# A change to a kernel

A Trainium2 kernel in raw Bass. Each change is traced through the code before it is run; then its result is given, and at the end why.

## The inputs

The reference program's inputs, by name, type and shape:

~~~text
L0_attn_x: float32 [4, 512, 256]
L0_attn_wq: float32 [256, 256]
L0_attn_wk: float32 [64, 256]
L0_attn_wv: float32 [64, 256]
L0_attn_wo: float32 [256, 256]
L0_ffn_SU_ug: float32 [256]
L0_ffn_SU_dp: float32 [1024]
L0_ffn_Wscale_ug: float32 [2048]
L0_ffn_Wscale_dp: float32 [256]
L0_ffn_W_up: float32 [1024, 256]
L0_ffn_W_gate: float32 [1024, 256]
L0_ffn_W_down: float32 [256, 1024]
L1_attn_weight_qkv: float32 [768, 256]
L1_attn_weight_out: float32 [256, 256]
L1_ffn_gate_weight: float32 [64, 256]
L1_ffn_e_score_correction_bias: float32 [64]
L1_ffn_gate_proj: float32 [64, 176, 256]
L1_ffn_up_proj: float32 [64, 176, 256]
L1_ffn_down_proj: float32 [64, 256, 176]
~~~

## The kernel

This version passes the check below. Parts that the changes do not touch are left out, as marked.

~~~python
import numpy as np
from contextlib import ExitStack
import concourse.bass as bass
from concourse import mybir
F32 = mybir.dt.float32
BF16 = mybir.dt.bfloat16
FP16 = mybir.dt.float16
U32 = mybir.dt.uint32
I32 = mybir.dt.int32
ALU = mybir.AluOpType
ACT = mybir.ActivationFunctionType
AX = mybir.AxisListType
P = 128
B, T, D = 4, 512, 256
TOK = B * T
NT = TOK // P
TPB = T // P
KD = D // P
EPS = 1e-5
H0, HKV, HD = 32, 8, 8
REP = H0 // HKV
QK = H0 * HD + HKV * HD
QKV = QK + HKV * HD
SCALE0 = HD ** -0.5
NP_ = 3
# ... lines 26 to 30 left out
NI0 = INTER0 // P
H1, DH1 = 16, 16
SCALE1 = DH1 ** -0.5
NE, TOPK, NG, TOPG = 64, 8, 8, 4
# ... lines 35 to 41 left out
NLOAD = NBLK + 4
# ... lines 43 to 50 left out
def sbuf(ctx, nc, name, shape, dt=F32):
    return ctx.enter_context(nc.sbuf_tensor(name, shape, dt))
def psum(ctx, nc, name, shape, dt=F32):
    return ctx.enter_context(nc.psum_tensor(name, shape, dt))
def sems(ctx, nc, *names):
    return [ctx.enter_context(nc.semaphore(n)) for n in names]
def prime(eng, *semaphores):
    for s in semaphores:
        eng.sem_inc(s, 1)
def apart(eng, sem):
    eng.sem_inc(sem, 1)
class Chain:
    def __init__(self, eng, sem):
        self.eng, self.sem, self.base, self.n = eng, sem, 0, 0
    def did(self, ins):
        ins.then_inc(self.sem, 1)
        self.n += 1
    def last(self):
        self.eng.wait_ge(self.sem, self.base + self.n)
    def step(self, ins):
        self.did(ins)
        self.last()
    def enter(self, i, per):
        self.start = self.n
        self.base = i * per
    def leave(self, count, per):
        assert self.n - self.start == per, (self.n - self.start, per)
        self.base, self.n = 0, self.start + count * per
def layer0(nc, t, x_sb, yn):
    ctx = ExitStack()
    with ctx:
# ... lines 82 to 91 stand in the diff
        causal = sbuf(ctx, nc, "a_causal", [P, P], BF16)
        mask = sbuf(ctx, nc, "a_mask", [P, T])
        w_qkv = sbuf(ctx, nc, "a_w_qkv", [P, KD, QKV])
# ... lines 95 to 103 stand in the diff
        mv = sbuf(ctx, nc, "a_mv", [P, NT, 2])
        var = sbuf(ctx, nc, "a_var", [P, NT])
        std = sbuf(ctx, nc, "a_std", [P, NT])
        rstd = sbuf(ctx, nc, "a_rstd", [P, NT])
        xnT = sbuf(ctx, nc, "a_xnT", [P, NX, KD, HALF])
        qk = sbuf(ctx, nc, "a_qk", [P, 2, QK])
# ... lines 110 to 117 stand in the diff
        qT = sbuf(ctx, nc, "a_qT", [RQ, NQ, HKV, T], BF16)
        kT = sbuf(ctx, nc, "a_kT", [RQ, 2, HKV, T], BF16)
        masked = sbuf(ctx, nc, "a_masked", [P, 2, T], BF16)
        headmax = sbuf(ctx, nc, "a_headmax", [P, 2, HKV, TPB])
        negmaxT = sbuf(ctx, nc, "a_negmaxT", [HKV * TPB, P])
        m_rest = sbuf(ctx, nc, "a_m_rest", [HKV * TPB, P])
        m_parts = sbuf(ctx, nc, "a_m_parts", [HKV * TPB, 2, NP_, P], BF16)
        probs = sbuf(ctx, nc, "a_probs", [P, HKV, 1280])
        y_raw = sbuf(ctx, nc, "a_y_raw", [P, T])
        rden = sbuf(ctx, nc, "a_rden", [P, TPB, 4])
        spare = probs[:, :, :].rearrange("p g c -> p (g c)")
        w_raw = spare[:, 0:4096].rearrange("p (k m i) -> p k m i", k=KD, m=2)
        wd_raw = spare[:, 4096:6144].rearrange("p (j d) -> p j d", d=D)
# ... lines 131 to 136 stand in the diff
        ps_t = psum(ctx, nc, "a_ps_t", [P, TPB, P])
        ps_f = psum(ctx, nc, "a_ps_f", [P, 512])
        ps_r = psum(ctx, nc, "a_ps_r", [P, 512])
        ps_parts = ps_r[:, :].bitcast(BF16).rearrange("p (m c) -> p m c", c=P)
        ps_h = (ps_f[:, :], ps_t[:, :, :].rearrange("p a c -> p (a c)"))
        (id_in, const_in, mask_in, ones_in, had_in, wgu_in, wd_in, wqkv_in, scale_in, dve_step, pool_step,
         had_ready, had_copied, down_had, down_copied, w_ready, v_clear, var_ready, std_ready, rstd_ready,
# ... lines 144 to 157 stand in the diff
        k_loaded = sems(ctx, nc, "a_k_loaded0", "a_k_loaded1")
        block = ctx.enter_context(nc.Block())
        UNITS = [[(0, 0)], [(3, 0), (1, P)], [(2, 0)]]
# ... lines 161 to 168 stand in the diff
        def parts_at(s):
            f = (s - 2) // 8 + EARLY - 1
            return f if s % 8 == 2 and f < NT else None
# ... lines 172 to 184 stand in the diff
            def store(f):
# ... lines 186 to 214 stand in the diff
                    sp.dma_start(qT[MROW + p:MROW + p + 1, n % NQ].rearrange("p g s -> p (g s)"),
# ... lines 216 to 222 stand in the diff
                if n:
                    load_maximum(n - 1)
                if n + TPB < NT:
# ... lines 226 to 238 stand in the diff
            q3 = qk[:, f % 2, :].rearrange("p (h c) -> p h c", c=HD)
            q4 = qk[:, f % 2, :].rearrange("p (h c r) -> p h c r", c=HD // 2, r=2)
            b4 = rot_b[:, :].rearrange("p (h c r) -> p h c r", c=HD // 2, r=2)
            cos = rope[:, f % TPB, 0:1, :].to_broadcast([P, QK // HD, HD])
            sin = rope[:, f % TPB, 1:2, :].rearrange("p a (c r) -> p a c r", r=2)
            ch.did(E.tensor_tensor(rot[:, :].rearrange("p (h c) -> p h c", c=HD), q3, cos, ALU.mult))
            for r in range(2):
                ch.did(E.tensor_tensor(b4[:, :, :, r], q4[:, :, :, 1 - r],
                                       sin[:, :, :, r].to_broadcast([P, QK // HD, HD // 2]), ALU.mult))
            ch.last()
# ... lines 249 to 297 stand in the diff
                    pool.wait_ge(m_in, (n - 1) * NP_ * 16)
                mp = m_parts[:, n % 2]
                nc.gpsimd.tensor_copy(mp[:, 0, :], negmaxT[:, :]).then_inc(m_split, 1)
                pool.wait_ge(m_split, n * NP_ + 1)
                nc.gpsimd.tensor_tensor(m_rest[:, :], negmaxT[:, :], mp[:, 0, :], ALU.subtract)\
                  .then_inc(m_rested, 1)
                pool.wait_ge(m_rested, n + 1)
                nc.gpsimd.tensor_copy(mp[:, 1, :], m_rest[:, :]).then_inc(m_split, 1)
                pool.wait_ge(m_split, n * NP_ + 2)
# ... lines 307 to 314 stand in the diff
                    split(n - 1)
                if f + 1 < NT:
                    normalize_x(nc.gpsimd, f + 1, xn_pool)
                if f < NT:
# ... lines 319 to 343 stand in the diff
                if n >= NX:
                    act.wait_ge(gu_ready, (n - NX + 1) * NI0)
                ps = ps_s[:, f % 2, 0:D] if f < EARLY else ps_r[:, 0:D]
                nc.scalar.activation(xnT[:, n % NX, :, f % 2 * P:(f % 2 + 1) * P],
                                     ps.rearrange("p (k c) -> p k c", k=KD), ACT.Copy).then_inc(xT_copied, 1)
            def copy_qkv(f):
                act.wait_ge(qkv_ready, f + 1)
                if f >= 2:
                    act.wait_ge(*rotated(f - 2))
                if f // TPB >= NV:
                    act.wait_ge(pv_done, (f // TPB - NV + 1) * 8)
                ps = ps_e[:, f % 2, :] if f < EARLY else ps_r[:, :]
                nc.scalar.activation(qk[:, f % 2, :], ps[:, 0:QK], ACT.Copy).then_inc(qkv_copied, 1)
                nc.scalar.activation(v_pad[:, f % (NV * TPB), :, 0:HD],
                                     ps[:, QK:QKV].rearrange("p (g d) -> p g d", d=HD),
                                     ACT.Copy).then_inc(qkv_copied, 1)
            def copy_parts(f):
                act.wait_ge(partsT_ready, f + 1)
# ... lines 362 to 384 stand in the diff
                nc.scalar.activation(w_gu[:, m, w, h * 512:(h + 1) * 512], ps_h[c % 2], ACT.Copy,
# ... lines 386 to 391 stand in the diff
                act.wait_ge(gu_ready, n * NI0 + i + 1)
                if n * NI0 + i >= 2:
                    act.wait_ge(h_ready, n * NI0 + i - 1)
                nc.scalar.activation(th[:, i % 2, :], ps_f[:, 0:HALF], ACT.Tanh,
                                     scale=half_g[:, i:i + 1]).then_inc(th_ready, 1)
            act.wait_ge(half_ready, 1)
            for s in range(END):
# ... lines 399 to 402 left out
                if y is not None:
                    act.wait_ge(pv_done, y + 1)
                    if y:
                        act.wait_ge(yT_ready, y)
                    nc.scalar.activation(y_raw[:, :], ps_y[:, :], ACT.Copy).then_inc(y_copied, 1)
                i = s - LAG
                if 0 <= i < HEADS:
# ... lines 410 to 416 stand in the diff
                        nc.scalar.activation(probs[:, i % HKV, UCOL[u]:UCOL[u + 1]],
                                             ps_e[:, (i * 3 + u) % 2, 0:w],
                                             ACT.Exp, scale=SCALE0).then_inc(exp_done, 1)
                f = front_at(s, 1)
# ... lines 421 to 429 left out
        def _(dve):
            V = nc.vector
            ch = Chain(dve, dve_step)
            def statistics(b0, b1):
                for f in range(b0 * TPB, b1 * TPB):
                    if f % TPB == 0:
                        dve.wait_ge(x_in[f // TPB], 16)
                    ch.did(V.bn_stats(stats[:, f, :], x_sb[:, f, :]))
                ch.last()
                for f in range(b0 * TPB, b1 * TPB):
                    ch.did(V.bn_aggr(mv[:, f, :], stats[:, f, :]))
                ch.last()
                s = slice(b0 * TPB, b1 * TPB)
                V.tensor_scalar(var[:, s], mv[:, s, 1], EPS, None, ALU.add).then_inc(var_ready, 1)
            def invert(b0, b1, n):
                s = slice(b0 * TPB, b1 * TPB)
# ... lines 446 to 468 stand in the diff
                if n >= 2:
                    dve.wait_ge(max_done, n - 1)
                for q, c in MUNITS[u]:
                    w = (q + 1) * P
# ... lines 473 to 476 left out
            def normalize(y):
                dve.wait_ge(yT_ready, y + 1)
                y4 = ps_t[:, :, :].rearrange("p a (j c) -> p a j c", c=VW)
                V.reciprocal(rden[:, :, :], y4[:, :, :, HD]).then_inc(den_ready, 1)
                dve.wait_ge(den_ready, y + 1)
# ... lines 482 to 484 left out
                V.tensor_tensor(o[:, :, G, :, h, :], y4[:, :, :, 0:HD],
                                rden[:, :, :].rearrange("p a (j c) -> p a j c", c=1)
                                .to_broadcast([P, TPB, 4, HD]), ALU.mult).then_inc(norm_done, 1)
            def gate(n, i):
                dve.wait_ge(th_ready, n * NI0 + i + 1)
                V.scalar_tensor_tensor(th[:, i % 2, :], th[:, i % 2, :], 1.0, ps_f[:, 0:HALF],
                                       ALU.add, ALU.mult).then_inc(g_ready, 1)
                if n and i == 0:
                    dve.wait_ge(down_ready, n * 2)
                dve.wait_ge(g_ready, n * NI0 + i + 1)
                V.scalar_tensor_tensor(hT[:, i, :], ps_f[:, HALF:2 * HALF], half_gu[:, i:i + 1],
                                       th[:, i % 2, :], ALU.mult, ALU.mult).then_inc(h_ready, 1)
            def add(n, i):
                f = n * 2 + i
                dve.wait_ge(down_ready, f + 1)
                V.tensor_tensor(x_sb[:, f, :], x_sb[:, f, :], ps_f[:, 0:D], ALU.add).then_inc(added, 1)
            for s in range(END):
# ... lines 502 to 504 left out
                if s % HKV == 1 and s > HKV and s // HKV <= STEPS:
                    n = s // HKV - 1
                    dve.wait_ge(mT_ready, n + 1)
                    if n:
                        dve.wait_ge(m_split, n * NP_)
# ... lines 510 to 514 left out
                if n is not None:
                    if c < NI0:
                        gate(n, c)
                    elif c % 2:
                        add(n, (c - NI0) // 2)
# ... lines 520 to 534 stand in the diff
                ps = ps_s[:, f % 2, :] if f < EARLY else ps_r[:, :]
                for k in range(KD):
                    ins = nc.tensor.transpose(ps[:, k * P:(k + 1) * P], yn[:, f, k * P:(k + 1) * P],
                                              ident[:, :])
                ins.then_inc(xT_ready, 1)
            def project(f):
# ... lines 541 to 545 left out
                    pe.wait_ge(staged, f)
                ps = ps_e[:, f % 2, :] if f < EARLY else ps_r[:, :]
                for k in range(KD):
                    ins = nc.tensor.matmul(ps[:, 0:QKV], xnT[:, f // 2 % NX, k, f % 2 * P:(f % 2 + 1) * P],
# ... lines 550 to 577 stand in the diff
            pe.wait_ge(wd_in, 16)
            wd = wd_raw.rearrange("p (c a) d -> p c (a d)", c=4)
            for c in range(4):
                if c >= 2:
                    pe.wait_ge(down_copied, c - 1)
                nc.tensor.matmul(ps_h[c % 2], had[:, 2, :], wd[:, c, :], start=True, stop=True)\
                  .then_inc(down_had, 1)
            pe.wait_ge(wgu_in, 32)
            pe.wait_ge(const_in, 48)
            for c in range(8):
                m, w, h = c // 4, c // 2 % 2, c % 2
                if c < 2:
                    pe.wait_ge(down_copied, 3 + c)
# ... lines 591 to 600 left out
            project(TPB)
            pe.wait_ge(ones_in, 32)
            def max_scores(i, u):
                n, g = divmod(i, HKV)
                b = n // REP
                if g == 0 and u == 0:
                    pe.wait_ge(q_loaded[n % NQ], (n // NQ + 1) * 9 * 16)
                    if n % REP == 0:
                        pe.wait_ge(k_loaded[b % 2], (b // 2 + 1) * 9 * 16)
                x = i * 3 + u
                if x >= 2:
                    pe.wait_ge(max_done, x - 1)
                else:
                    pe.wait_ge(xT_copied, EARLY)
# ... lines 615 to 620 left out
            def key_scores(i, u):
                n, g = divmod(i, HKV)
                b = n // REP
                if g == 0 and u == 0:
                    pe.wait_ge(m_in, (n + 1) * NP_ * 16)
# ... lines 626 to 628 left out
                else:
                    pe.wait_ge(qkv_copied, EARLY * 2)
# ... lines 631 to 636 left out
                ins.then_inc(st_ready, 1)
            def values(y, u):
                n, G = divmod(y, 2)
                b = n // REP
                if u == 0:
                    if y:
                        pe.wait_ge(y_copied, y)
# ... lines 644 to 653 left out
            def transpose_y(y):
                pe.wait_ge(y_copied, y + 1)
                if y:
                    pe.wait_ge(norm_done, y)
# ... lines 658 to 661 left out
                ins.then_inc(yT_ready, 1)
            def transpose_max(n):
                pe.wait_ge(max_done, (n + 1) * HKV * 3)
# ... lines 665 to 667 left out
                if y > 0:
                    pe.wait_ge(norm_done, min(y, 2 * STEPS))
                if n:
                    pe.wait_ge(neg_ready, n)
                nc.tensor.transpose(ps_t[0:HKV * TPB, 0, :],
                                    headmax[:, n % 2].rearrange("p g a -> p (g a)"),
                                    ident[:, :]).then_inc(mT_ready, 1)
            def gate_up(n, i):
                if n * NI0 + i:
                    pe.wait_ge(h_ready, n * NI0 + i)
# ... lines 678 to 688 left out
            def down(n, i, part):
                f = n * 2 + i
                if part == 0:
                    pe.wait_ge(h_ready, (n + 1) * NI0)
# ... lines 693 to 699 stand in the diff
                if part:
                    ins.then_inc(down_ready, 1)
            for s in range(END):
# ... lines 703 to 737 left out
def layer1_front(nc, t, x_sb, yn, xT, logits):
    ctx = ExitStack()
    with ctx:
        ident = sbuf(ctx, nc, "c_ident", [P, P])
# ... lines 742 to 747 left out
        var = sbuf(ctx, nc, "c_var", [P, NT])
        std = sbuf(ctx, nc, "c_std", [P, NT])
# ... lines 750 to 754 left out
        (w_in, step, yT_ready, yT_copied, o_ready, x_added, var_ready, std_ready, rstd_ready, xn_ready,
         xn_stored, xT_ready, xT_copied, r_ready, r_copied) = sems(
# ... lines 757 to 761 left out
        def _(sp):
            sp.dma_start(ident[:, :], t["ident"]).then_inc(w_in, 16)
# ... lines 764 to 770 left out
        def _(pool):
            for n in range(NT):
                pool.wait_ge(rstd_ready, n // TPB + 1)
                nc.gpsimd.tensor_scalar(xn[:, n, :], x_sb[:, n, :], mv[:, n, 0:1], rstd[:, n:n + 1],
                                        ALU.subtract, ALU.mult).then_inc(xn_ready, 1)
        @block.scalar
        def _(act):
            def copy_yT(n):
                act.wait_ge(yT_ready, n + 1)
                if n >= 2:
                    act.wait_ge(o_ready, n - 1)
                nc.scalar.activation(yT[:, n % 2, :], ps_yT[:, n % 2, 0:D], ACT.Copy).then_inc(yT_copied, 1)
            def root(b):
                act.wait_ge(var_ready, b + 1)
                nc.scalar.activation(std[:, b * TPB:(b + 1) * TPB], var[:, b * TPB:(b + 1) * TPB],
                                     ACT.Sqrt).then_inc(std_ready, 1)
            def copy_xT(n):
                act.wait_ge(xT_ready, n + 1)
                nc.scalar.activation(xT[:, n, :], ps_xT[:, n % 2, 0:D], ACT.Copy).then_inc(xT_copied, 1)
            def copy_r(n):
                act.wait_ge(r_ready, n + 1)
                nc.scalar.activation(logits[:, n, :], ps_r[:, n % 2, 0:NE], ACT.Copy).then_inc(r_copied, 1)
# ... lines 793 to 806 left out
        def _(dve):
            ch = Chain(dve, step)
            V = nc.vector
            for b in range(B):
# ... lines 811 to 825 left out
                V.tensor_scalar(var[:, s], mv[:, s, 1], EPS, None, ALU.add).then_inc(var_ready, 1)
                dve.wait_ge(std_ready, b + 1)
                V.reciprocal(rstd[:, s], std[:, s]).then_inc(rstd_ready, 1)
        @block.tensor
        def _(pe):
            pe.wait_ge(w_in, 48)
            def transpose_y(n):
# ... lines 833 to 837 left out
                ins.then_inc(yT_ready, 1)
# ... lines 839 to 875 left out
def layer1_routing(nc, t, logits, xT, qkv1, block_expert, expert_f, inv, dst, last):
    ctx = ExitStack()
    with ctx:
        NOH, POOL = 10, 5
        w_qkv = sbuf(ctx, nc, "d_w_qkv", [P, KD, 3 * D])
# ... lines 881 to 895 left out
        row = sbuf(ctx, nc, "d_row", [P, NLOAD])
# ... lines 897 to 940 left out
        def _(sp):
# ... lines 942 to 956 left out
            sp.dma_start(t["blocks"].rearrange("(c p) -> p c", p=P), be_i[:, :],
                         allow_slow_non_contiguous=True).then_inc(be_out, 16)
            sp.dma_start(t["blocks_f"].rearrange("(c p) -> p c", p=P), be[:, :],
                         allow_slow_non_contiguous=True).then_inc(be_out, 16)
# ... lines 961 to 968 left out
        def _(pool):
# ... lines 970 to 975 left out
        def _(act):
# ... lines 977 to 982 left out
        def _(dve):
# ... lines 984 to 1049 left out
            src = 0
            for k in range(6):
# ... lines 1052 to 1054 left out
                src = 1 + k % 2
# ... lines 1056 to 1095 left out
        def _(pe):
# ... lines 1097 to 1112 left out
            for a in range(2):
# ... lines 1114 to 1116 left out
                last = (a + 1) * half - 1
# ... lines 1118 to 1131 left out
            rest = {24: (14, 0), 48: (14, 1), 72: (15, 0), 96: (15, 1)}
# ... lines 1133 to 1141 left out
def layer1_experts(nc, t, x_sb, qkv1, block_expert, expert_f, inv, dst, last):
    ctx = ExitStack()
    with ctx:
        NS, NW, NY, NQ = 8, 8, 4, 4
        LEAD, NF = 2, 6
        PAIRS = B * (B + 1) // 2
        ident = sbuf(ctx, nc, "e_ident", [P, P])
# ... lines 1149 to 1179 left out
        x_in = sems(ctx, nc, *(f"e_x_in{i}" for i in range(NS)))
# ... lines 1181 to 1184 left out
        (dve_step, summed, x_done_a, x_done_b, stored) = sems(
            ctx, nc, "e_dve_step", "e_summed", "e_x_done_a", "e_x_done_b", "e_stored")
# ... lines 1187 to 1201 left out
        def part(j):
            n, x = divmod(j, BPN)
            if x < 4 * B:
                return n, x // 4, x % 4
            x -= 4 * B + 1
            if x < 0:
                return n, B - 1, 5
            return (n, x // 7, 6 + x % 7) if x < 7 * B else (n, 0, None)
        @block.sync
        def _(sp):
# ... lines 1212 to 1240 left out
        def _(pool):
# ... lines 1242 to 1261 left out
        def _(act):
# ... lines 1263 to 1268 left out
            def copy_y(j):
# ... lines 1270 to 1273 left out
                nc.scalar.activation(y[:, j % NY, :], ps_y[:, 0:D], ACT.Copy,
                                     scale=weight[:, j % NQ:j % NQ + 1]).then_inc(y_copied, 1)
            for j in range(NBLK + 2):
# ... lines 1277 to 1283 left out
                if k == 5:
                    act.wait_ge(s_ready, n * B + B)
                    nc.scalar.activation(e1[:, :, :], s1[:, :, :], ACT.Exp,
                                         scale=SCALE1).then_inc(e_ready, 1)
# ... lines 1288 to 1294 left out
        def _(dve):
# ... lines 1296 to 1308 left out
            def gate(j):
# ... lines 1310 to 1312 left out
                V.tensor_tensor(h[:, j % 2, :], sg[:, j % 2, :], ps_gu[:, j % 2, INTER1:2 * INTER1],
                                ALU.mult).then_inc(h_ready, 1)
# ... lines 1315 to 1319 left out
            def attention(n, l, k):
# ... lines 1321 to 1333 left out
                if k == 3:
                    ch.step(V.tensor_reduce(mx[:, :], s.rearrange("p m h -> p h m"),
                                            AX.X, ALU.max))
                    V.tensor_tensor(s, s,
                                    mx[:, :].rearrange("p (a h) -> p a h", a=1).to_broadcast([P, m, H1]),
                                    ALU.subtract).then_inc(s_ready, 1)
# ... lines 1340 to 1353 left out
                if k == 8:
                    V.tensor_reduce(y1[:, :], prod[:, 0:m, :].rearrange("p m d -> p d m"),
                                    AX.X, ALU.add).then_inc(y1_ready, 1)
# ... lines 1357 to 1381 left out
        def _(pe):
            pe.wait_ge(const_in, 48)
            def transpose_x(j):
                pe.wait_ge(x_in[j % NS], (j // NS + 1) * 16)
# ... lines 1386 to 1393 left out
            def gate_up(j, expert):
                pe.wait_ge(xT_copied, j + 1)
                pe.wait_ge(w_ready, expert + 1)
# ... lines 1397 to 1410 left out
            def down(j, expert):
                pe.wait_ge(hT_copied, j + 1)
                if j:
                    pe.wait_ge(y_copied, j)
# ... lines 1415 to 1422 left out
            for j in range(NBLK + 2):
# ... lines 1424 to 1435 left out
                if k == 9:
                    pe.wait_ge(y1_ready, n * B + l + 1)
# ... lines 1438 to 1440 left out
                    ins.then_inc(yT_ready, 1)
                if k == 10:
                    pe.wait_ge(yT_copied, n * B + l + 1)
# ... lines 1444 to 1457 left out
def kernel_program(nc, t):
    ctx = ExitStack()
    with ctx:
        x_sb = sbuf(ctx, nc, "x_sb", [P, NT, D])
# ... lines 1462 to 1465 left out
        dst = sbuf(ctx, nc, "dst", [P, NLOAD], U32)
        block_expert = sbuf(ctx, nc, "block_expert", [1, 2 * P], I32)
        expert_f = sbuf(ctx, nc, "expert_f", [P, 2 * P])
        last = sbuf(ctx, nc, "last", [1, NE], I32)
# ... lines 1470 to 1474 left out
def constants():
# ... lines 1476 to 1481 left out
    causal = np.where(np.arange(P)[None, :] > np.arange(P)[:, None], -3e38, 0.0)
    c["mask"] = np.concatenate([np.zeros((P, T - P)), causal], axis=1).astype(np.float32)
    c["causal"] = causal.T.astype(np.dtype("bfloat16"))
    before = np.arange(P)[:, None] < np.arange(P)[None, :]
# ... lines 1486 to 1504 left out
def kernel(**inputs):
    import numpy as _np
    import concourse.bacc as _bacc
    from concourse import mybir as _mybir
    from concourse.bass_utils import run_bass_kernel_spmd as _run
# ... lines 1510 to 1524 stand in the diff
    given["e_down"] = a["L1_ffn_down_proj"].reshape(NE, D, 2, HI1).transpose(0, 3, 2, 1)
    nc = _bacc.Bacc("TRN2", target_bir_lowering=False, num_devices=1)
    arrays, t = {}, {}
    for name, v in given.items():
        arrays[name] = _np.ascontiguousarray(v)
# ... lines 1530 to 1537 left out
~~~

## The check

Each version is built for the chip and then run in the instruction-level simulator with its race detector on. The run must end, and the outputs must be finite and agree with the reference within bounds. A version can fail by a data race, a semaphore race, a deadlock, NaN or inf, wrong values, a read of memory that it has not written, or a refusal by the build. The simulator fills memory that was never written with NaN and refuses most reads of bytes that still belong to an earlier tile.

## Change 1, to the kernel above

~~~diff
--- before.py
+++ after.py
@@ -82,10 +82,11 @@
         HEADS = B * H0 // REP * REP
         STEPS = HEADS // HKV
         LAG, END = 12, HEADS + 12 + 5
-        EARLY = TPB + 1
+        EARLY, OWN = TPB + 1, TPB
+        FFN0 = 4
         HALF = T // 2
         NQ, NV, NX = 3, 3, 3
-        STEPS_R = 10
+        STEPS_R, NS_ = 7, NP_ * 2 + 2
         RQ = MROW + NP_
         ident = sbuf(ctx, nc, "a_ident", [P, P])
         identb = sbuf(ctx, nc, "a_identb", [P, P], BF16)
@@ -95,9 +96,8 @@
         rope = sbuf(ctx, nc, "a_rope", [P, TPB, 2, HD])
         w_gu = sbuf(ctx, nc, "a_w_gu", [P, KD, 2, INTER0])
         w_down = sbuf(ctx, nc, "a_w_down", [P, NI0, D])
-        su_ug = sbuf(ctx, nc, "a_su_ug", [P, KD])
-        su_dp = sbuf(ctx, nc, "a_su_dp", [P, NI0])
-        ws_ug = sbuf(ctx, nc, "a_ws_ug", [P, 2, NI0])
+        scales = sbuf(ctx, nc, "a_scales", [P, KD + 3 * NI0])
+        warm = sbuf(ctx, nc, "a_warm", [P, 1])
         half_g = sbuf(ctx, nc, "a_half_g", [P, NI0])
         half_gu = sbuf(ctx, nc, "a_half_gu", [P, NI0])
         stats = sbuf(ctx, nc, "a_stats", [P, NT, 6])
@@ -110,8 +110,8 @@
         rot = sbuf(ctx, nc, "a_rot", [P, QK])
         rot_b = sbuf(ctx, nc, "a_rot_b", [P, QK])
         rest = sbuf(ctx, nc, "a_rest", [P, QK])
-        parts = sbuf(ctx, nc, "a_parts", [P, 2, NP_ * QK], BF16)
-        stage = sbuf(ctx, nc, "a_stage", [P, 2, NP_ * 2 + 2, P], BF16)
+        parts = sbuf(ctx, nc, "a_parts", [P, 2, NS_ * P], BF16)
+        stage = sbuf(ctx, nc, "a_stage", [P, 2, NS_, P], BF16)
         v_pad = sbuf(ctx, nc, "a_v_pad", [P, NV * TPB, HKV, VW])
         th = sbuf(ctx, nc, "a_th", [P, 2, HALF])
         hT = sbuf(ctx, nc, "a_hT", [P, NI0, HALF])
@@ -131,6 +131,8 @@
         wd_a = spare[:, 6144:8192].rearrange("p (j d) -> p j d", d=D)
         had = spare[:, 8192:8576].rearrange("p (a c) -> p a c", c=P)
         ws_dp = spare[:, 8576:8832]
+        su_ug, su_dp = scales[:, 0:KD], scales[:, KD:KD + NI0]
+        ws_ug = scales[:, KD + NI0:KD + 3 * NI0].rearrange("p (m i) -> p m i", m=2)
         ps_s = psum(ctx, nc, "a_ps_s", [P, 2, 512])
         ps_e = psum(ctx, nc, "a_ps_e", [P, 2, 512])
         ps_y = psum(ctx, nc, "a_ps_y", [P, 512])
@@ -144,14 +146,14 @@
          xn_dve, xn_pool, xT_ready, xT_copied, qkv_ready, qkv_copied, parts_dve, parts_pool,
          partsT_ready, staged, gu_ready, th_ready, g_ready, h_ready, down_ready, added,
          max_ready, max_done, mT_ready, neg_ready, m_rested, m_split, m_in, st_ready, exp_done, pv_done,
-         y_copied, yT_ready, den_ready, norm_done, rot_dve, rot_pool, half_ready) = sems(
+         y_copied, yT_ready, den_ready, norm_done, rot_dve, rot_pool, half_ready, warm_set, pad_set) = sems(
             ctx, nc, *("a_" + s for s in (
                 "id_in const_in mask_in ones_in had_in wgu_in wd_in wqkv_in scale_in dve_step pool_step "
                 "had_ready had_copied down_had down_copied w_ready v_clear var_ready std_ready rstd_ready "
                 "xn_dve xn_pool xT_ready xT_copied qkv_ready qkv_copied parts_dve parts_pool "
                 "partsT_ready staged gu_ready th_ready g_ready h_ready down_ready added "
                 "max_ready max_done mT_ready neg_ready m_rested m_split m_in st_ready exp_done pv_done "
-                "y_copied yT_ready den_ready norm_done rot_dve rot_pool half_ready").split()))
+                "y_copied yT_ready den_ready norm_done rot_dve rot_pool half_ready warm_set pad_set").split()))
         x_in = sems(ctx, nc, *(f"a_x_in{b}" for b in range(B)))
         q_loaded = sems(ctx, nc, *(f"a_q_loaded{i}" for i in range(NQ)))
         stored = sems(ctx, nc, "a_stored0", "a_stored1")
@@ -161,8 +163,8 @@
         UCOL = [0, 512, 1024, 1280]
         MUNITS = [[(3, 0)], [(2, 0), (0, 3 * P)], [(1, 0)]]
         def ffn_at(s):
-            n, c = divmod(s, 16)
-            return (n, c) if 0 <= s < 16 * 2 * B and c < 12 else (None, None)
+            n, c = divmod(s - FFN0, 16)
+            return (n, c) if 0 <= n < 2 * B and c < 12 else (None, None)
         def front_at(s, c):
             f = s // 8 + EARLY
             return f if s >= 0 and s % 8 == c and f < NT else None
@@ -172,13 +174,31 @@
         def group_at(s, c):
             n = s - LAG - 4 - c
             return n // 4 if n >= 0 and n % 4 == 0 and n < HEADS else None
+        def part_rows(b, h0, h1):
+            return t["qk_parts"][b].rearrange("m p s -> (m p) s")[h0 * NP_ * HD:h1 * NP_ * HD]
+        def load_k(eng, b):
+            if b >= 2:
+                eng.wait_ge(st_ready, (b - 1) * 32 * 3)
+            for j in range(NP_):
+                for i in range(NP_):
+                    r = (j * NP_ + i) * HD
+                    eng.dma_start(kT[r:r + HD, b % 2],
+                                  part_rows(b, H0, H0 + HKV).rearrange("(h j d) s -> j d h s", j=NP_, d=HD)[j])\
+                       .then_inc(k_loaded[b % 2], 16)
         @block.sync
         def _(sp):
+            def load_x(b):
+                sp.dma_start(x_sb[:, TPB * b:TPB * (b + 1), :],
+                             t["x"][T * b:T * (b + 1), :].rearrange("(i p) d -> p i d", p=P))\
+                  .then_inc(x_in[b], 16)
+            load_x(1)
             sp.dma_start(had, t["had"]).then_inc(had_in, 16)
             sp.dma_start(wd_raw, t["w_downT"].rearrange("(j p) d -> p j d", p=P)).then_inc(wd_in, 16)
             for m, name in enumerate(("w_gateT", "w_upT")):
                 sp.dma_start(w_raw[:, :, m, :],
                              t[name].rearrange("(k p) i -> p k i", p=P)).then_inc(wgu_in, 16)
+            load_x(2)
+            load_x(3)
             sp.dma_start(mask[:, :], t["mask"]).then_inc(mask_in, 16)
             for r in range(2):
                 sp.dma_start(kT[MROW:RQ, r], t["ones"].to_broadcast([NP_, HKV, T])).then_inc(ones_in, 16)
@@ -186,29 +206,15 @@
                 sp.wait_ge(staged, f + 1)
                 sp.dma_start(t["qk_parts"][f // TPB, :, :, f % TPB * P:(f % TPB + 1) * P]
                              .rearrange("m p s -> p m s"), stage[:, f % 2]).then_inc(stored[f % 2], 16)
-            def load_k(b):
-                for r in range(2):
-                    sp.wait_ge(stored[r], (b + 1) * TPB // 2 * 16)
-                if b >= 2:
-                    sp.wait_ge(st_ready, (b - 1) * 32 * 3)
-                for i in range(NP_):
-                    for j in range(NP_):
-                        r = (i * NP_ + j) * HD
-                        slot, row = ((6, 0), (7, 0), (7, 64))[j]
-                        sp.dma_start(kT[r:r + HD, b % 2],
-                                     t["qk_parts"][b, slot, row:row + HKV * HD]
-                                     .rearrange("(h d) s -> d h s", d=HD)).then_inc(k_loaded[b % 2], 16)
             def load_q(n):
                 b, h = divmod(n, REP)
                 if n >= NQ:
                     sp.wait_ge(st_ready, (n - NQ + 1) * HKV * 3)
-                for i in range(NP_):
-                    for j in range(NP_):
-                        r = (i * NP_ + j) * HD
-                        sp.dma_start(qT[r:r + HD, n % NQ],
-                                     t["qk_parts"][b, 2 * i:2 * i + 2]
-                                     .rearrange("m (g h d) s -> h d (m g) s", d=HD, h=REP)[h])\
-                          .then_inc(q_loaded[n % NQ], 16)
+                for j in range(NP_):
+                    r = j * NP_ * HD
+                    sp.dma_start(qT[r:r + NP_ * HD, n % NQ],
+                                 part_rows(b, 0, H0).rearrange("(g h x) s -> h x g s", h=REP, x=NP_ * HD)[h])\
+                      .then_inc(q_loaded[n % NQ], 16)
             def load_maximum(n):
                 sp.wait_ge(m_split, (n + 1) * NP_)
                 for p in range(NP_):
@@ -216,7 +222,8 @@
                                  m_parts[:, n % 2, p, :]).then_inc(m_in, 16)
             for f in range(TPB):
                 store(f)
-            load_k(0)
+            for r in range(2):
+                sp.wait_ge(stored[r], TPB // 2 * 16)
             for n in range(NQ):
                 load_q(n)
             for n in range(STEPS + 1):
@@ -226,13 +233,15 @@
                     store(n + TPB)
                 m = n + 1
                 if m % TPB == 0 and m < STEPS:
-                    load_k(m // TPB)
+                    for r in range(2):
+                        sp.wait_ge(stored[r], (m + TPB) // 2 * 16)
+                    load_k(sp, m // TPB)
                 if NQ <= m < STEPS:
                     load_q(m)
         def rotated(f):
-            return (rot_dve, f * STEPS_R + 3) if f < EARLY else (rot_pool, (f - EARLY) * STEPS_R + 3)
+            return (rot_dve, f * STEPS_R + 3) if f < OWN else (rot_pool, (f - OWN) * STEPS_R + 3)
         def rotate(eng, E, f, did, done):
-            n = 0 if f < EARLY else EARLY
+            n = 0 if f < OWN else OWN
             ch = Chain(eng, did)
             ch.base = (f - n) * STEPS_R
             eng.wait_ge(qkv_copied, (f + 1) * 2)
@@ -249,49 +258,22 @@
             ch.step(E.tensor_tensor(rot[:, :], rot[:, :], rot_b[:, :], ALU.add))
             if f >= 2:
                 eng.wait_ge(partsT_ready, f - 1)
-            nq, nk = H0 * HD, HKV * HD
-            def part(p):
-                return ((parts[:, f % 2, p * nq:(p + 1) * nq], slice(0, nq)),
-                        (parts[:, f % 2, NP_ * nq + p * nk:NP_ * nq + (p + 1) * nk], slice(nq, QK)))
-            for o, c in part(0):
-                ch.did(E.tensor_copy(o, rot[:, c]))
-            ch.last()
-            for o, c in part(0):
-                ch.did(E.tensor_tensor(rest[:, c], rot[:, c], o, ALU.subtract))
-            ch.last()
-            for o, c in part(1):
-                ch.did(E.tensor_copy(o, rest[:, c]))
-            ch.last()
-            for (o, c), (o1, _) in zip(part(2), part(1)):
-                ins = E.tensor_tensor(o, rest[:, c], o1, ALU.subtract)
-                ins.then_inc(done, 1)
-            eng.wait_ge(done, (f - n + 1) * 2)
+            heads = parts[:, f % 2, 0:NP_ * QK].rearrange("p (h i d) -> p h i d", i=NP_, d=HD)
+            rot3, rest3 = (x[:, :].rearrange("p (h d) -> p h d", d=HD) for x in (rot, rest))
+            ch.step(E.tensor_copy(heads[:, :, 0, :], rot3))
+            ch.step(E.tensor_tensor(rest3, rot3, heads[:, :, 0, :], ALU.subtract))
+            ch.step(E.tensor_copy(heads[:, :, 1, :], rest3))
+            E.tensor_tensor(heads[:, :, 2, :], rest3, heads[:, :, 1, :], ALU.subtract).then_inc(done, 1)
+            eng.wait_ge(done, f - n + 1)
         def normalize_x(E, f, done):
             E.tensor_scalar(yn[:, f, :], x_sb[:, f, :], mv[:, f, 0:1], rstd[:, f:f + 1],
                             ALU.subtract, ALU.mult).then_inc(done, 1)
         @block.gpsimd
         def _(pool):
+            pool.memset(parts[:, :, NP_ * QK:], 0.0).then_inc(pad_set, 1)
             pool.memset(v_pad[:, :, :, :], 0.0).then_inc(v_clear, 1)
             pool.wait_ge(v_clear, 1)
             pool.memset(v_pad[:, :, :, HD:HD + 1], 1.0).then_inc(v_clear, 1)
-            PRE = 6 + NI0
-            ch = Chain(pool, pool_step)
-            pool.wait_ge(down_copied, 4)
-            src, dst = wd_a, wd_raw
-            for h in (1, 2, 4):
-                a = src.rearrange("p (u r h) d -> p u r (h d)", r=2, h=h)
-                o = dst.rearrange("p (u r h) d -> p u r (h d)", r=2, h=h)
-                ch.did(nc.gpsimd.tensor_tensor(o[:, :, 0, :], a[:, :, 0, :], a[:, :, 1, :], ALU.add))
-                ch.step(nc.gpsimd.tensor_tensor(o[:, :, 1, :], a[:, :, 0, :], a[:, :, 1, :], ALU.subtract))
-                src, dst = dst, src
-            pool.wait_ge(scale_in, 64)
-            for j in range(NI0):
-                ch.did(nc.gpsimd.tensor_scalar(dst[:, j, :], src[:, j, :], su_dp[:, j:j + 1], None,
-                                               ALU.mult))
-            ch.last()
-            assert ch.n == PRE
-            scale = ws_dp.rearrange("p (a d) -> p a d", a=1).to_broadcast([P, NI0, D])
-            nc.gpsimd.tensor_tensor(w_down[:, :, :], dst, scale, ALU.mult).then_inc(w_ready, 1)
             def split(n):
                 pool.wait_ge(neg_ready, n + 1)
                 if n >= 2:
@@ -307,8 +289,11 @@
                 nc.gpsimd.tensor_tensor(mp[:, 2, :], m_rest[:, :], mp[:, 1, :], ALU.subtract)\
                   .then_inc(m_split, 1)
             pool.wait_ge(rstd_ready, 2)
+            normalize_x(nc.gpsimd, TPB, xn_pool)
             normalize_x(nc.gpsimd, EARLY, xn_pool)
-            pool.wait_ge(parts_dve, EARLY * 2)
+            pool.wait_ge(parts_dve, OWN)
+            rotate(pool, nc.gpsimd, TPB, rot_pool, parts_pool)
+            pool.wait_ge(rstd_ready, 3)
             for n in range(STEPS + 1):
                 f = n + EARLY
                 if n:
@@ -319,25 +304,16 @@
                     rotate(pool, nc.gpsimd, f, rot_pool, parts_pool)
         @block.scalar
         def _(act):
-            for b in range(B):
-                act.dma_start(x_sb[:, TPB * b:TPB * (b + 1), :],
-                              t["x"][T * b:T * (b + 1), :].rearrange("(i p) d -> p i d", p=P))\
-                   .then_inc(x_in[b], 16)
-                if b == 0:
-                    act.dma_start(ident[:, :], t["ident"]).then_inc(id_in, 16)
-                    for c0, c1, name in ((0, H0 * HD, "wqT"), (H0 * HD, QK, "wkT"), (QK, QKV, "wvT")):
-                        act.dma_start(w_qkv[:, :, c0:c1],
-                                      t[name].rearrange("(k p) i -> p k i", p=P)).then_inc(wqkv_in, 16)
-                    act.dma_start(rope[:, :, :, :], t["rope"]).then_inc(const_in, 16)
-                    act.dma_start(identb[:, :], t["identb"]).then_inc(const_in, 16)
-                    act.dma_start(causal[:, :], t["causal"]).then_inc(const_in, 16)
-                    act.dma_start(su_ug[:, :], t["su_ug"].rearrange("(k p) -> p k", p=P),
-                                  allow_slow_non_contiguous=True).then_inc(scale_in, 16)
-                    act.dma_start(su_dp[:, :], t["su_dp"].rearrange("(k p) -> p k", p=P),
-                                  allow_slow_non_contiguous=True).then_inc(scale_in, 16)
-                    act.dma_start(ws_ug[:, :, :], t["ws_ug"].rearrange("(m i p) -> p m i", p=P, m=2),
-                                  allow_slow_non_contiguous=True).then_inc(scale_in, 16)
-                    act.dma_start(ws_dp, t["ws_dp"].partition_broadcast(P)).then_inc(scale_in, 16)
+            act.dma_start(x_sb[:, 0:TPB, :], t["x"][0:T, :].rearrange("(i p) d -> p i d", p=P)).then_inc(x_in[0], 16)
+            act.dma_start(ident[:, :], t["ident"]).then_inc(id_in, 16)
+            act.dma_start(w_qkv[:, :, :], t["w_qkv0T"].rearrange("(k p) i -> p k i", p=P)).then_inc(wqkv_in, 16)
+            act.dma_start(rope[:, :, :, :], t["rope"]).then_inc(const_in, 16)
+            act.dma_start(identb[:, :], t["identb"]).then_inc(const_in, 16)
+            act.dma_start(causal[:, :], t["causal"]).then_inc(const_in, 16)
+            act.dma_start(scales[:, :], t["scales"]).then_inc(scale_in, 16)
+            act.dma_start(ws_dp, t["ws_dp"]).then_inc(scale_in, 16)
+            act.wait_ge(warm_set, 1)
+            nc.scalar.activation(warm[:, :], warm[:, :], ACT.Sqrt).then_inc(warm_set, 1)
             def copy_xT(f):
                 act.wait_ge(xT_ready, f + 1)
                 n = f // 2
@@ -362,23 +338,27 @@
                 if f >= 2:
                     act.wait_ge(stored[f % 2], f // 2 * 16)
                 nc.scalar.activation(stage[:, f % 2], ps_parts, ACT.Copy).then_inc(staged, 1)
-            act.wait_ge(var_ready, 1)
-            nc.scalar.activation(std[:, 0:TPB], var[:, 0:TPB], ACT.Sqrt).then_inc(std_ready, 1)
+            def root(b0, b1, n):
+                act.wait_ge(var_ready, n)
+                nc.scalar.activation(std[:, b0 * TPB:b1 * TPB], var[:, b0 * TPB:b1 * TPB], ACT.Sqrt)\
+                   .then_inc(std_ready, 1)
+            def copy_down(c):
+                act.wait_ge(down_had, c + 1)
+                nc.scalar.activation(wd_a[:, 2 * c:2 * c + 2, :],
+                                     ps_h[c % 2].rearrange("p (j d) -> p j d", d=D),
+                                     ACT.Copy).then_inc(down_copied, 1)
+            root(0, 1, 1)
             for f in range(TPB):
                 copy_xT(f)
             act.wait_ge(v_clear, 2)
             for f in range(2):
                 copy_qkv(f)
-            act.wait_ge(var_ready, 2)
-            nc.scalar.activation(std[:, TPB:NT], var[:, TPB:NT], ACT.Sqrt).then_inc(std_ready, 1)
-            for f in range(2, TPB):
-                copy_qkv(f)
+            root(1, 2, 2)
+            copy_qkv(2)
             for c in range(4):
-                act.wait_ge(down_had, c + 1)
-                nc.scalar.activation(wd_a[:, 2 * c:2 * c + 2, :],
-                                     ps_h[c % 2].rearrange("p (j d) -> p j d", d=D),
-                                     ACT.Copy).then_inc(down_copied, 1)
-            act.wait_ge(scale_in, 64)
+                copy_down(c)
+            copy_qkv(3)
+            act.wait_ge(scale_in, 32)
             for c in range(8):
                 m, w, h = c // 4, c // 2 % 2, c % 2
                 act.wait_ge(had_ready, c + 1)
@@ -386,6 +366,10 @@
                                      scale=su_ug[:, m:m + 1]).then_inc(had_copied, 1)
                 if c % 2:
                     copy_parts(c // 2)
+            for r in range(2):
+                act.wait_ge(stored[r], TPB // 2 * 16)
+            load_k(act, 0)
+            root(2, B, 3)
             copy_xT(TPB)
             copy_qkv(TPB)
             def tanh(n, i):
@@ -410,7 +394,7 @@
                     if i >= 8:
                         act.wait_ge(pv_done, i // 4 - 1)
                     elif i == 0:
-                        act.wait_ge(w_ready, 1)
+                        act.wait_ge(w_ready, 2)
                     for u in range(3):
                         act.wait_ge(st_ready, i * 3 + u + 1)
                         w = UCOL[u + 1] - UCOL[u]
@@ -446,23 +430,44 @@
                 dve.wait_ge(std_ready, n)
                 V.reciprocal(rstd[:, s], std[:, s]).then_inc(rstd_ready, 1)
                 dve.wait_ge(rstd_ready, n)
+            V.memset(warm[:, :], 1.0).then_inc(warm_set, 1)
             statistics(0, 1)
             invert(0, 1, 1)
             for f in range(TPB):
                 normalize_x(V, f, xn_dve)
-            statistics(1, B)
+            statistics(1, 2)
             dve.wait_ge(const_in, 48)
             rotate(dve, V, 0, rot_dve, parts_dve)
-            invert(1, B, 2)
-            normalize_x(V, TPB, xn_dve)
-            for f in range(1, EARLY):
+            invert(1, 2, 2)
+            for f in range(1, OWN):
                 rotate(dve, V, f, rot_dve, parts_dve)
-            dve.wait_ge(scale_in, 64)
+            statistics(2, B)
+            invert(2, B, 3)
+            dve.wait_ge(scale_in, 32)
             V.tensor_scalar(half_g[:, :], ws_ug[:, 1, :], 0.5, None, ALU.mult).then_inc(half_ready, 1)
             dve.wait_ge(half_ready, 1)
             V.tensor_tensor(half_gu[:, :], half_g[:, :], ws_ug[:, 0, :], ALU.mult).then_inc(half_ready, 1)
             dve.wait_ge(half_ready, 2)
             dve.wait_ge(mask_in, 16)
+            def down_piece(n):
+                if n == 0:
+                    dve.wait_ge(down_copied, 4)
+                if n < 6:
+                    h, src, dst = 1 << n // 2, (wd_a, wd_raw, wd_a)[n // 2], (wd_raw, wd_a, wd_raw)[n // 2]
+                    a = src.rearrange("p (u r h) d -> p u r (h d)", r=2, h=h)
+                    o = dst.rearrange("p (u r h) d -> p u r (h d)", r=2, h=h)
+                    ch.step(V.tensor_tensor(o[:, :, n % 2, :], a[:, :, 0, :], a[:, :, 1, :],
+                                            ALU.subtract if n % 2 else ALU.add))
+                elif n < 8:
+                    s = slice((n - 6) * 4, (n - 5) * 4)
+                    ch.step(V.tensor_tensor(wd_raw[:, s, :], wd_raw[:, s, :],
+                                            su_dp[:, s].rearrange("p (j a) -> p j a", a=1)
+                                            .to_broadcast([P, 4, D]), ALU.mult))
+                else:
+                    s = slice((n - 8) * 4, (n - 7) * 4)
+                    V.tensor_tensor(w_down[:, s, :], wd_raw[:, s, :],
+                                    ws_dp.rearrange("p (a d) -> p a d", a=1).to_broadcast([P, 4, D]),
+                                    ALU.mult).then_inc(w_ready, 1)
             def max_unit(i, u):
                 n = i * 3 + u
                 dve.wait_ge(max_ready, n + 1)
@@ -520,15 +525,19 @@
                 if s < HEADS:
                     max_unit(s, 1)
                     max_unit(s, 2)
+                if s < 10:
+                    down_piece(s)
         @block.tensor
         def _(pe):
             def transpose_x(f):
+                if f < OWN:
+                    pe.wait_ge(xn_dve, f + 1)
+                else:
+                    pe.wait_ge(xn_pool, f - OWN + 1)
                 if f < EARLY:
-                    pe.wait_ge(xn_dve, f + 1)
                     if f >= 2:
                         pe.wait_ge(xT_copied, f - 1)
                 else:
-                    pe.wait_ge(xn_pool, f - EARLY + 1)
                     if f >= 6:
                         pe.wait_ge(qkv_copied, f * 2)
                     pe.wait_ge(staged, min(f - 1, TPB))
@@ -550,28 +559,22 @@
                                            w_qkv[:, k, :], start=(k == 0), stop=(k == KD - 1))
                 ins.then_inc(qkv_ready, 1)
             def parts_T(f):
-                if f < EARLY:
-                    pe.wait_ge(parts_dve, (f + 1) * 2)
+                if f < OWN:
+                    pe.wait_ge(parts_dve, f + 1)
                 else:
-                    pe.wait_ge(parts_pool, (f - EARLY + 1) * 2)
+                    pe.wait_ge(parts_pool, f - OWN + 1)
                 if f >= TPB:
                     pe.wait_ge(xT_copied, min(f + 2, NT))
                 if f:
                     pe.wait_ge(staged, f)
-                for p in range(NP_):
-                    for m in range(2):
-                        nc.tensor.transpose(ps_parts[:, p * 2 + m, :],
-                                            parts[:, f % 2, (p * 2 + m) * P:(p * 2 + m + 1) * P],
-                                            identb[:, :])
-                for p in range(2):
-                    ins = nc.tensor.transpose(ps_parts[:, NP_ * 2 + p, :],
-                                              parts[:, f % 2, NP_ * H0 * HD + p * HKV * HD:
-                                                    NP_ * H0 * HD + (p + 2) * HKV * HD], identb[:, :])
+                for m in range(NS_):
+                    ins = nc.tensor.transpose(ps_parts[:, m, :], parts[:, f % 2, m * P:(m + 1) * P], identb[:, :])
                 ins.then_inc(partsT_ready, 1)
             pe.wait_ge(id_in, 16)
+            pe.wait_ge(pad_set, 1)
             for f in range(TPB):
                 transpose_x(f)
-            pe.wait_ge(wqkv_in, 48)
+            pe.wait_ge(wqkv_in, 16)
             for f in range(TPB):
                 project(f)
             pe.wait_ge(had_in, 16)
@@ -693,7 +696,7 @@
                     if i:
                         pe.wait_ge(added, f)
                     if f == 0:
-                        pe.wait_ge(w_ready, 1)
+                        pe.wait_ge(w_ready, 2)
                 for k in range(part * 4, part * 4 + 4):
                     ins = nc.tensor.matmul(ps_f[:, 0:D], hT[:, k, i * P:(i + 1) * P], w_down[:, k, :],
                                            start=(k == 0), stop=(k == NI0 - 1))
@@ -1510,15 +1513,15 @@
     a = {k: _np.asarray(v) for k, v in inputs.items()}
     given = constants()
     given["x"] = a["L0_attn_x"].reshape(TOK, D)
-    for name, key in (("wqT", "L0_attn_wq"), ("wkT", "L0_attn_wk"), ("wvT", "L0_attn_wv"),
-                      ("woT", "L0_attn_wo"), ("w_upT", "L0_ffn_W_up"), ("w_gateT", "L0_ffn_W_gate"),
+    given["w_qkv0T"] = _np.concatenate([a[key].T for key in ("L0_attn_wq", "L0_attn_wk", "L0_attn_wv")], axis=1)
+    for name, key in (("woT", "L0_attn_wo"), ("w_upT", "L0_ffn_W_up"), ("w_gateT", "L0_ffn_W_gate"),
                       ("w_downT", "L0_ffn_W_down"), ("w_qkv1T", "L1_attn_weight_qkv"),
                       ("wo1T", "L1_attn_weight_out"), ("routerT", "L1_ffn_gate_weight")):
         given[name] = a[key].T
-    for name, key in (("su_ug", "L0_ffn_SU_ug"), ("su_dp", "L0_ffn_SU_dp"),
-                      ("ws_ug", "L0_ffn_Wscale_ug"), ("ws_dp", "L0_ffn_Wscale_dp"),
-                      ("router_bias", "L1_ffn_e_score_correction_bias")):
-        given[name] = a[key]
+    given["router_bias"] = a["L1_ffn_e_score_correction_bias"]
+    given["scales"] = _np.concatenate([a[key].reshape(-1, P).T for key in
+                                       ("L0_ffn_SU_ug", "L0_ffn_SU_dp", "L0_ffn_Wscale_ug")], axis=1)
+    given["ws_dp"] = _np.broadcast_to(a["L0_ffn_Wscale_dp"], (P, D))
     given["e_gu"] = _np.concatenate(
         [a[key].reshape(NE, INTER1, KD, P).transpose(0, 3, 2, 1)
          for key in ("L1_ffn_gate_proj", "L1_ffn_up_proj")], axis=-1)
~~~

### Trace

1. The diff, hunk by hunk.
- Constants: `OWN = TPB = 4`, `FFN0 = 4`, `STEPS_R` 10 to 7, `NS_ = 8`.
- Buffers: `su_ug`, `su_dp`, `ws_ug` become views of `scales`; `warm` is new; `parts` is [P, 2, 1024].
- Semaphores: `warm_set` and `pad_set` are added.
- `ffn_at` is shifted by `FFN0`; `part_rows` and a new `load_k(eng, b)` appear.
- SP: the x loads move here; `load_q` issues fewer DMAs on `q_loaded`; the `stored` waits move to the callers.
- `rotate`: head-major parts, one `done` increment.
- Pool: pad memset, down-weight work removed, `rotate` of block 4 added.
- ACT: merged loads, warm Sqrt, reordered copies, `load_k(act, 0)`.
- DVE: statistics in three parts, `down_piece`.
- PE: `transpose_x`, `parts_T`, and the `wqkv_in` and `w_ready` thresholds.
- Host: merged input arrays.

2. Is the layout of the new parts consistent? QK = 320, so NP_·QK = 960 and 64 pad columns reach 1024 = 8·128. Column h·24 + i·8 + d becomes row (m p) of `qk_parts`. Keys start at row 32·24 = 768 and end at 960. `"(h j d) s -> j d h s"[j]` gives [8, 8, 512], which matches `kT[r:r + HD, b % 2]`. For queries, `"(g h x) s -> h x g s"[h]` gives [24, 8, 512], which matches `qT[r:r + 24, n % NQ]`. Row (j·3+i)·8+d pairs query part i with key part j, so all nine products are still there.

3. Are the pad columns written before PE reads them? `pool.memset(parts[:, :, NP_ * QK:], 0.0).then_inc(pad_set, 1)` meets `pe.wait_ge(pad_set, 1)` ahead of every `parts_T`. The disjoint columns 0:960 are written by DVE and Pool.

4. Chain counts in `rotate`: three `did`, one `step` for the add, then three `step`s, which is 7 = `STEPS_R`. The final subtract increments `done` once, and `eng.wait_ge(done, f - n + 1)` agrees. `parts_T` waits for `f + 1` or `f - OWN + 1`. Shared `rot`, `rot_b` and `rest` pass from DVE to Pool through `pool.wait_ge(parts_dve, OWN)`, 4 completions.

5. Statistics and x: `x_in[1..3]` are now incremented from SP, 16 each, and `dve.wait_ge(x_in[f // TPB], 16)` still fits. `var_ready` reaches 1, 2, 3 with `root(…, n)` and `invert(…, n)`. Pool normalizes blocks 4 and 5 after `rstd_ready` 2, which covers batch 1, and later blocks after 3.

6. `down_piece`: at n = 0 it waits for `down_copied` 4, which implies that all four PE reads of `wd_raw` ended. `1 << n // 2` gives 1, 2, 4, with buffers wd_a to wd_raw to wd_a to wd_raw, and the scaling uses `wd_raw`. The last two pieces raise `w_ready` to 2, at s = 8 and 9. Both waits ask for 2. The first exp, at s = 12, overwrites the aliasing `probs` only after that wait.

7. Now each load semaphore against its waiter. `k_loaded`: `load_k` has 3·3 DMAs of 16, which is 144; the PE wait `(b // 2 + 1) * 9 * 16` gives 144 for b = 0. It agrees.
   `q_loaded`: the new body is `for j in range(NP_)` with one DMA, `.then_inc(q_loaded[n % NQ], 16)`. That is 3·16 = 48 per load. The waiter in `max_scores` is `pe.wait_ge(q_loaded[n % NQ], (n // NQ + 1) * 9 * 16)`. It lies between the hunks ending at old line 577 and starting at 693, so no hunk alters it. At i = 0, u = 0, n = 0 it asks for 144.

8. Can later loads make up the missing 96? `q_loaded[0]` is next raised by `load_q(3)`. SP reaches that in its loop at n = 2. Before it come `load_maximum(0)` at n = 1 and `load_maximum(1)` at n = 2, each with `sp.wait_ge(m_split, (n + 1) * NP_)`, so 3 and then 6. `m_split` comes from Pool's `split`, which waits for `neg_ready`, which depends on the maxima transposed by `transpose_max(0)`. That transpose waits for `max_done` (0+1)·8·3 = 24, and `max_unit` waits for `max_ready`, which follows the `max_scores` matmuls. Also `load_q(3)` itself waits for `st_ready` 1·8·3 = 24. PE sits in `max_scores(0, 0)` with the semaphore at 48.
   No other printed line increments `q_loaded`. The loads for n = 1 and 2 go to `q_loaded[1]` and `q_loaded[2]`, so the counts never pool. The cycle PE, DVE, Pool, SP, PE is closed.

9. Does execution reach that wait without an earlier fault? SP issues x[1], had, weights, x[2], x[3], mask and ones without blocking. `store(f)` follows `staged`. ACT does `copy_down` 0 to 3 before `copy_qkv(3)`; PE issues all four projections first, and the down matmuls wait only on `down_copied`, so no cycle arises there. ACT's `load_k(act, 0)` follows `stored[r]` at 2·16 = 32, which the four early stores supply. `store(4)` cannot add to that count early, since `staged` 5 comes from ACT later. `transpose_x(4)` waits for `xn_pool` 1, which Pool gives after `rstd_ready` 2.

10. `warm`: DVE writes it, ACT waits for `warm_set` 1 and raises it to 2, and no printed line waits for 2. `scales` and `ws_dp` give 32 on `scale_in`, as waited. `w_qkv` gives 16 on `wqkv_in`, as waited. Host shapes: `scales` has 2 + 8 + 16 = KD + 3·NI0 columns if NI0 = 8, as the pieces assume.

11. Does the `FFN0` shift bring a second trouble? `copy_xT(6)` has n = 3 and waits for `gu_ready` 8. Front block 6 occupies s = 8..15, while `gate_up(0, i)` now runs at s = 4 + i, up to 11, and each after the first needs `h_ready` through ACT's tanh for the preceding `gate_up`. An early `copy_xT(6)` on ACT would block that tanh. The exact step of the call is in left-out lines, so this stays open; it would come after step 8 and be of the same kind.

12. Weighing: the shortfall of 48 against 144 holds on every schedule and is met at the first attention score of layer 0. Neither a race nor an illegal operand appeared ahead of it in the printed lines. The Trainium skill's hang page names an unsatisfiable semaphore wait as a usual cause of a hang, and its DMA page has each copy add its 16 only once. The forecast is a deadlock, with PE held on `q_loaded[0]`.

Verdict before the run: it deadlocks (chance of passing: 2 in 100).

### Result

The version deadlocked.

~~~text
DeadlockException: Deadlock detected!
simulate(): machine quiescent with 16 timeline(s) still parked — deadlock:
  Core 0: ACT waits for PE, PE waits for SP, SP waits for ACT.
  Core 0: ACT is stuck at I-706 (Activation, kernel.py:323): a_xT_ready (Se
~~~

## Trying a fix

Steps 7 and 8 found it. The message's "PE waits for SP" is `q_loaded[0]`, 48 against 144; SP likely waits for `staged` 5 in `store(4)`, and ACT for `a_xT_ready`. The message is cut there. The wait must count `NP_` loads; `load_q` keeps its merged form.

~~~diff
--- before.py
+++ after.py
@@ -608,5 +608,5 @@
                 b = n // REP
                 if g == 0 and u == 0:
-                    pe.wait_ge(q_loaded[n % NQ], (n // NQ + 1) * 9 * 16)
+                    pe.wait_ge(q_loaded[n % NQ], (n // NQ + 1) * NP_ * 16)
                     if n % REP == 0:
                         pe.wait_ge(k_loaded[b % 2], (b // 2 + 1) * 9 * 16)
~~~

Each query load adds 48, and the new wait asks for exactly 48 per use of a slot, so every row has landed. `k_loaded` keeps its nine loads. The risk is step 11: `copy_xT(6)` needs `gu_ready` 8, likely given only at s = 11, while `parts_T(5)` at s = 10 needs that copy. A second deadlock is more likely than not. Chance of passing: 36 in 100.

The patched version deadlocked.

~~~text
DeadlockException: Deadlock detected!
simulate(): machine quiescent with 12 timeline(s) still parked — deadlock:
  Core 0: PE waits for ACT, ACT waits for PE.
  Core 0: PE is stuck at I-4152 (EventSemaphore, just before kernel.py:571): a_xT_copied (Sem123) is 6 and must be >= 7. ACT I-729 (Activation, kernel.py:323) would add 1, but ACT is stuck at it; 9 more instructions would add to it.
  Core 0: ACT is stuck at I-729 (Activation, kernel.py:323): a_gu_ready (Sem130) is 6 and must be >= 8. PE I-4166 (Matmult, kernel.py:688) would add 1, but comes 13 instructions after I-4152, where PE is stuck; 57 more instructions would add to it.
  Core 0: PL is stuck at I-310 (TensorTensor, kernel.py:253): a_qkv_copied (Sem125) is 12 and must be >= 14. ACT I-741 (Activation, kernel.py:332) would add 1, but comes 8 instructions after I-729, where ACT is stuck; 19 more instructions would
~~~

### A second try, on top of the first

The first fault is gone: `q_loaded` no longer appears, and a second fault that it hid now shows, the one step 11 left open. PE, at `a_xT_copied` 6 of 7, is in `parts_T(5)`, which asks for `min(f + 2, NT)`. ACT's `copy_xT(6)` has n = 3 and, with `NX` = 3, asks for `gu_ready` 8, to reuse slot 0 of `xnT`. It is 6: `FFN0 = 4` moved gate-up 0 to s = 4 to 11, while `parts_at` puts `parts_T(5)` at s = 10, before the last two. PL only waits behind ACT. The copy needs a slot whose gate-up reads ended earlier. A fourth slot supplies it and keeps `FFN0`, which lets `w_ready` 2 precede the down matmuls. Lowering the wait to the 6 that can come would have the copy overwrite slot 0 before the last two gate-ups read it.

~~~diff
--- before.py
+++ after.py
@@ -86,5 +86,5 @@
         FFN0 = 4
         HALF = T // 2
-        NQ, NV, NX = 3, 3, 3
+        NQ, NV, NX = 3, 3, 4
         STEPS_R, NS_ = 7, NP_ * 2 + 2
         RQ = MROW + NP_
~~~

With four slots `copy_xT(6)` and `copy_xT(7)` wait for no gate-up. `copy_xT(8)` needs `gu_ready` 8, given at s = 11, before its block at s = 24; later blocks gain 16 steps for each 8 counts. All printed indices use `NX`. The new slot costs 2·256·4 = 2048 bytes per partition, and the space total rests partly on left-out lines. That and a third hidden fault are the risks. Chance of passing: 80 in 100.

The patched version passed the check.

The run confirms both repairs together: it ends and agrees with the reference, so the fourth `xnT` slot fits; nothing was run on a chip. The two patches together cure both faults, and the change's merged loads and `FFN0 = 4` stay. It gives up 2048 bytes per partition in layer 0. The first try rightly marked its reading of SP at `staged` 5 as likely, since left-out lines may bear on it. Its forecast of a second deadlock held.

## Why change 1 failed

A wait must not ask for more than the increments that can come before it: that arithmetic in the code decides the query loads. Before the change nine copies of 16 matched the wait. A chip would hang too: the Trainium skill's page on debugging hangs lists unsatisfiable semaphore waits as a cause. Not run there.

The second fault has a sister rule: the increments may exist, but in their engine's stream they must not stand behind a wait that can end only after the waiter has gone on. Before the change gate-up 0 held s = 0 to 7, so its reads of slot 0 were issued before block 6 came up for copying.

The trace in hindsight. Step 7 decided it: 48 delivered against 144 awaited, with the right wait quoted. Step 8 names the wrong ring: "The cycle PE, DVE, Pool, SP, PE is closed". The message has SP waiting on ACT and ACT on PE, so SP likely parks at n = 0 in `store(4)`, before `load_maximum(0)`. The conclusion that slot 0 gets no further load still stands.

Step 11's doubt about `FFN0` was right: that deadlock came next, after step 8's, as it said. It named ACT's tanh as what the copy blocks; in the run PE itself was also held, in `parts_T(5)`, ahead of the missing gate-ups. The printed `parts_at` and the `xT_copied` wait in `parts_T` pointed to that. Step 9's "wait only on `down_copied`" leaves out the printed `had_in` and `wd_in` waits, which SP's opening loads satisfy. Step 1's "the x loads move here" holds only for x[1] to x[3]; the load of x[0] stays on ACT. Step 10 assumed `NI0` = 8; the second message's `gu_ready` target of 8 bears it out.

To carry over. When DMAs on a semaphore are merged, recount the increments per load and compare them with every wait on that semaphore, including waits outside the diff; here 9 copies became 3 while PE still asked for 9·16. When work is moved to later steps, also check that each buffer it reads is still released before the step that reuses it.
